# A change to a kernel

A Trainium2 kernel in raw Bass for eight cores. Each change is traced through the code before it is run; then its result is given, and at the end why.

## The inputs

From the reference program:

~~~python
kernel_name = 'mk_seq_postln_d1_jaxref_4096_abcd1f'
def setup_inputs(seed: int = 0):
    np.random.seed(seed)
    _w = jnp.asarray
    def _L0_attn_setup():
        import jax, jax.numpy as jnp
        import numpy as np
        B, T, D = (1, 2048, 4096)
        H, G = (32, 8)
        HD = D // H
        REP = H // G
        KV_DIM = 2 * HD * G
        key = jax.random.key(seed)
        k0, k1, k2, k3 = jax.random.split(key, 4)
        x = jax.random.normal(k0, (B, T, D), dtype=jnp.float32)
        Wq = jax.random.normal(k1, (D, D), dtype=jnp.float32) * 0.02
        Wkv = jax.random.normal(k2, (D, KV_DIM), dtype=jnp.float32) * 0.02
        Wo = jax.random.normal(k3, (D, D), dtype=jnp.float32) * 0.02
        bo = jnp.zeros((D,), dtype=jnp.float32)
        return {'x': x, 'Wq': Wq, 'Wkv': Wkv, 'Wo': Wo, 'bo': bo}
    _L0_attn_in = _L0_attn_setup()
    def _L0_ffn_setup():
        import jax, jax.numpy as jnp
        import numpy as np
        B_, S, D_IN, D_OUT = (4, 2048, 4096, 4096)
        N, RANK, ALPHA = (8, 16, 32)
        SCALE = ALPHA / RANK
        key = jax.random.key(seed)
        kx, ka, kb, kw, kbias = jax.random.split(key, 5)
        x = jax.random.normal(kx, (B_, S, D_IN), dtype=jnp.float32)
        lora_A = jax.random.normal(ka, (N, RANK, D_IN), dtype=jnp.float32) * (1.0 / np.sqrt(D_IN))
        lora_B = jax.random.normal(kb, (N, D_OUT, RANK), dtype=jnp.float32) * (1.0 / np.sqrt(RANK))
        W = jax.random.normal(kw, (D_OUT, D_IN), dtype=jnp.float32) * (1.0 / np.sqrt(D_IN))
        bias = jax.random.normal(kbias, (D_OUT,), dtype=jnp.float32) * 0.01
        lora_weights = jnp.full((N,), 1.0 / N, dtype=jnp.float32)
        return {'x': x, 'lora_A': lora_A, 'lora_B': lora_B, 'W': W, 'bias': bias, 'lora_weights': lora_weights}
    _L0_ffn_in = _L0_ffn_setup()
    _d = {
        "L0_attn_x": _L0_attn_in["x"],
        "L0_attn_Wq": _L0_attn_in["Wq"],
        "L0_attn_Wkv": _L0_attn_in["Wkv"],
        "L0_attn_Wo": _L0_attn_in["Wo"],
        "L0_attn_bo": _L0_attn_in["bo"],
        "L0_ffn_lora_A": _L0_ffn_in["lora_A"],
        "L0_ffn_lora_B": _L0_ffn_in["lora_B"],
        "L0_ffn_W": _L0_ffn_in["W"],
        "L0_ffn_bias": _L0_ffn_in["bias"],
        "L0_ffn_lora_weights": _L0_ffn_in["lora_weights"],
    }
    _x0 = _d["L0_attn_x"]
    _d["L0_attn_x"] = jax.random.normal(jax.random.fold_in(jax.random.key(seed), 1), (4, 2048, 4096), dtype=_x0.dtype)
    del _x0
    return _d
~~~

## The kernel

This version passes the check below. Parts that the changes do not touch are left out, as marked.

~~~python
import numpy as np
from contextlib import ExitStack
import concourse.bass as bass
import concourse.mybir as mybir
from concourse.bass_utils import run_bass_kernel_spmd
F32 = mybir.dt.float32
BF16 = mybir.dt.bfloat16
U8 = mybir.dt.uint8
AF = mybir.ActivationFunctionType
ALU = mybir.AluOpType
D = 4096
DC = 32
B = 4
T = 2048
TOK = 1024
H = 32
QTS = 8
NXT = 32
XW = 256
NB = 8
FW = 512
SM_SCALE = 1.0 / float(np.sqrt(128.0))
# ... lines 23 to 65 stand in the diff
    d_xo = nc.dram_tensor("xo", [QTS, NB, 128, FW], F32, kind="ExternalInput").ap()
    d_wq = nc.dram_tensor("wq", [H, 128, DC, 128], F32, kind="ExternalInput").ap()
    d_wo = nc.dram_tensor("wo", [NB, 128, DC, FW], F32, kind="ExternalInput").ap()
    d_wt = nc.dram_tensor("wt", [NB, 128, DC, FW], F32, kind="ExternalInput").ap()
    d_wkv = nc.dram_tensor("wkv", [128, DC, 512], F32, kind="ExternalInput").ap()
    d_lat = nc.dram_tensor("lat", [128, DC, 128], F32, kind="ExternalInput").ap()
    d_lbt = nc.dram_tensor("lbt", [128, D], F32, kind="ExternalInput").ap()
    d_lw = nc.dram_tensor("lw", [128, 1], F32, kind="ExternalInput").ap()
    d_bo = nc.dram_tensor("bo", [NB, FW], F32, kind="ExternalInput").ap()
# ... lines 75 to 82 stand in the diff
    def vf32(off, cols):
        return arena[:, off:off + 4 * cols].bitcast(F32)
    kv = vbf(OFF_KV, 32768).rearrange("p (g t w c) -> p g t w c", g=2, t=4, w=2)
    wkv = vbf(OFF_WKV, DC * 512)
    xt = [vbf(o, DC * XW) for o in OFF_XT]
    xm = vbf(OFF_XM, 4 * DC * XW).rearrange("p (s k c) -> p s k c", s=4, k=DC)
    wq = [vbf(OFF_WQ + 8192 * s, DC * 128) for s in range(2)]
    s_big = [vf32(o, 2048) for o in OFF_S_BIG]
    s_small = vf32(OFF_S_SMALL, 1024)
    p_big = [vbf(o, 2048) for o in OFF_P_BIG]
    p_small = [vbf(o, 1024) for o in OFF_P_SMALL]
    pt_big = [vbf(OFF_PT_BIG[0], 16 * 256), vbf(OFF_PT_BIG[1], 14 * 256)]
# ... lines 95 to 114 stand in the diff
    lw = small[:, 385:386]
    mv = small[:, 386:402].rearrange("p (i s) -> p i s", i=QTS)
    sd = small[:, 402:410]
    rstd = small[:, 410:418]
    nmr = small[:, 418:426]
    mx = small[:, 426:434]
# ... lines 121 to 137 stand in the diff
            return P[(i % 2) * 2 + a // 2][:, (a % 2) * 512:(a % 2) * 512 + 256]
        def s_ps(n):
# ... lines 140 to 145 stand in the diff
            return 7 - d % 4, d % 4
        def pieces(d):
            sb, ss = step_tiles(d)
            big, sml = (2 * sb + 2) * 128, (2 * ss + 2) * 128
            return [(0, sb, 0, 1024, 1), (0, ss, 0, sml, 0), (0, sb, 1024, big - 1024, 1),
                    (1, sb, 0, 1024, 3), (1, ss, 0, sml, 2), (1, sb, 1024, big - 1024, 3)]
# ... lines 152 to 156 left out
        def wq_piece(g, h, c):
            dst = wq[h % 2].rearrange("p (k w) -> p k w", k=DC)
            g.dma_start(out=dst[:, 4 * c:4 * c + 4, :],
                        in_=d_wq[h][:, 4 * c:4 * c + 4, :]).then_inc(S["wq%d" % (h % 2)], 16)
        def pool_program(g):
            for c in range(4):
                g.dma_start(out=wkv.rearrange("p (k w) -> p k w", k=DC)[:, 8 * c:8 * c + 8, :],
                            in_=d_wkv[:, 8 * c:8 * c + 8, :]).then_inc(S["wkv%d" % c], 16)
                g.dma_start(out=xt[x_slot(0)].rearrange("p (k w) -> p k w", k=DC)[:, 8 * c:8 * c + 8, :],
                            in_=d_xs[0][:, 8 * c:8 * c + 8, :]).then_inc(S["x0p%d" % c], 16)
            for i in range(1, NXT):
                if i >= 6:
                    g.wait_ge(S["t_kv"], 4 * (i - 6) + 4)
                g.dma_start(out=xt[x_slot(i)].rearrange("p (k w) -> p k w", k=DC),
# ... lines 171 to 173 left out
                        wq_piece(g, i - 26, c)
            g.wait_ge(S["t_kv"], 4 * NXT)
            g.dma_start(out=mask, in_=d_mask).then_inc(S["mask"], 16)
            for h in range(2, H):
                g.wait_ge(S["t_q"], 2 * (h - 2) + 2)
                for c in range(8):
# ... lines 180 to 208 stand in the diff
                if i == 0:
                    for c in range(4):
                        t.wait_ge(S["wkv%d" % c], 16)
                        t.wait_ge(S["x0p%d" % c], 16)
                        for a in range(4):
                            for kc in range(8 * c, 8 * c + 8):
                                if a < 2:
                                    mm = t.matmul(kv_acc(i, a), wkv[:, kc * 512 + a * 128:kc * 512 + a * 128 + 128],
                                                  x[:, kc * XW:(kc + 1) * XW], start=(kc == 0), stop=(kc == DC - 1))
                                else:
                                    mm = t.matmul(kv_acc(i, a), x[:, kc * XW + (a - 2) * 128:kc * XW + (a - 1) * 128],
                                                  wkv[:, kc * 512 + 256:kc * 512 + 512], start=(kc == 0), stop=(kc == DC - 1))
                            if c == 3:
                                mm.then_inc(S["t_kv"], 1)
                    continue
                t.wait_ge(S["x%d" % x_slot(i)], 16 * (x_turn(i) + (0 if x_slot(i) == x_slot(0) else 1)))
                for a in range(4):
                    if i >= 2 and a < 2:
                        t.wait_ge(S["a_kv"], 2 * (i - 2) + a + 1)
                    if i >= 2 and a >= 2:
                        t.wait_ge(S["v_kv"], 2 * (i - 2) + a - 1)
                    for kc in range(DC):
                        if a < 2:
                            mm = t.matmul(kv_acc(i, a), wkv[:, kc * 512 + a * 128:kc * 512 + a * 128 + 128],
                                          x[:, kc * XW:(kc + 1) * XW], start=(kc == 0), stop=(kc == DC - 1))
                        else:
                            mm = t.matmul(kv_acc(i, a), x[:, kc * XW + (a - 2) * 128:kc * XW + (a - 1) * 128],
                                          wkv[:, kc * 512 + 256:kc * 512 + 512], start=(kc == 0), stop=(kc == DC - 1))
                    mm.then_inc(S["t_kv"], 1)
            def q_products():
                for n in range(64):
                    h, hf = q_task(n)
                    t.wait_ge(S["wq%d" % (h % 2)], 128 * (h // 2 + 1))
                    if n < 2:
                        t.wait_ge(S["a_kv"], 2 * NXT)
                        t.wait_ge(S["v_kv"], 2 * NXT)
                    else:
                        t.wait_ge(S["a_q"], n - 1)
                    out = q_ps(n).rearrange("p (s c) -> p s c", s=2)
                    for kc in range(DC):
                        mm = t.matmul(out, wq[h % 2][:, kc * 128:(kc + 1) * 128], xm[:, 2 * hf:2 * hf + 2, kc, :],
                                      start=(kc == 0), stop=(kc == DC - 1))
# ... lines 251 to 286 stand in the diff
            def pv(d, small_one):
                p = d // 4
                g = p // 2
                sb, ss = step_tiles(d)
                if small_one:
                    tile, out, pt = ss, PV_SMALL, pt_small[d % 2]
                    t.wait_ge(S["tr0"], 16 * (d + 1))
                    t.wait_ge(S["tr2"], 16 * (d + 1))
                    if d >= 1:
                        t.wait_ge(S["a_ctx"], 2 * (d - 1) + 2)
                else:
# ... lines 298 to 300 left out
                    if d >= 1:
                        t.wait_ge(S["a_ctx"], 2 * (d - 1) + 1)
                for kc in range(2 * tile + 2):
                    mm = t.matmul(out, kv[:, g // 4, g % 4, 1, kc * 128:(kc + 1) * 128], pt[:, kc * 256:(kc + 1) * 256],
                                  start=(kc == 0), stop=(kc == 2 * tile + 1))
                mm.then_inc(S["t_pv"], 1)
            def scores(d, c):
                hh, tile, k0, nk, _ = pieces(d)[c]
# ... lines 309 to 311 left out
                if n < 2:
                    t.wait_ge(S["a_kv"], 2 * NXT)
                    t.wait_ge(S["v_kv"], 2 * NXT)
                else:
                    t.wait_ge(S["v_s"], n - 1)
                if d % 4 == 0 and c == 0:
                    t.wait_ge(S["a_q"], 4 * p + 4)
                for w0 in range(0, nk, 512):
                    w1 = min(nk, w0 + 512)
                    masked = c % 3 != 0 and w1 == nk
                    mm = t.matmul(s_ps(n)[:, w0:w1], qb[p % 2][hh][:, tile * 128:(tile + 1) * 128],
                                  kv[:, g // 4, g % 4, 0, k0 + w0:k0 + w1], start=True, stop=not masked)
                if c % 3 != 0:
                    if n == 1:
                        t.wait_ge(S["mask"], 16)
                    mm = t.matmul(s_ps(n)[:, nk - 256:nk], mask[:, 256:384], mask[:, 0:256], start=False, stop=True)
# ... lines 328 to 364 stand in the diff
                for a in range(2):
                    sc.wait_ge(S["t_kv"], 4 * i + a + 1)
                    dst = kv[:, a, t, 0, :].rearrange("p (k c) -> p k c", k=16)[:, 4 * jj + e:4 * jj + e + 3:2, :]
                    sc.copy(dst, kv_acc(i, a).rearrange("p (u c) -> p u c", u=2)).then_inc(S["a_kv"], 1)
            def q_out(n):
                h, hf = q_task(n)
                p = h // 2
                sc.wait_ge(S["t_q"], n + 1)
                if n % 4 == 0 and p >= 2:
                    sc.wait_ge(S["t_s"], 24 * (p - 1))
                sc.copy(qb[p % 2][h % 2][:, hf * 512:hf * 512 + 512], q_ps(n)).then_inc(S["a_q"], 1)
            def ctx_out(d, small_one):
                p = d // 4
# ... lines 378 to 386 stand in the diff
                hh = cls // 2
                last_piece = (1, 2, 4, 5)[cls]
                n = (2 * ss + 2) * 128 if cls % 2 == 0 else (2 * sb + 2) * 128
                src = s_small if cls % 2 == 0 else s_big[hh]
                dst = p_small[hh] if cls % 2 == 0 else p_big[hh]
                col = (d % 2) * 4 + cls
                sc.wait_ge(S["v_s"], 6 * d + last_piece + 1)
                if d >= 1:
                    sc.wait_ge(S["tr%d" % cls], 16 * d)
                sc.activation(dst[:, 0:n], src[:, 0:n], AF.Exp, bias=mx[:, col:col + 1], scale=-1.0,
                              accum_out=ls[:, col:col + 1]).then_inc(S["a_exp"], 1)
# ... lines 398 to 404 left out
                    ctx_out(d - 2, True)
                exp_row(d, 1)
                exp_row(d, 2)
                exp_row(d, 3)
                if d < 60:
                    q_out(4 + d)
# ... lines 411 to 433 stand in the diff
                t, e, jj = TILE_ORDER[i]
                for u in range(2):
                    kc = 2 * (2 * jj + u) + e
                    v.wait_ge(S["t_kv"], 4 * i + 2 + u + 1)
                    v.tensor_copy(kv[:, :, t, 1, kc * 128:(kc + 1) * 128],
                                  kv_acc(i, 2 + u).rearrange("p (g c) -> p g c", g=2)).then_inc(S["v_kv"], 1)
            def shifted(d, c):
                hh, tile, k0, nk, cls = pieces(d)[c]
                n = 6 * d + c
                col = (d % 2) * 4 + cls
                v.wait_ge(S["t_s"], n + 1)
                if cls == 0 and d >= 1:
                    v.wait_ge(S["a_exp"], 4 * (d - 1) + 3)
                if cls == 2:
                    v.wait_ge(S["a_exp"], 4 * d + 1)
                if cls % 2 == 1 and k0 == 0 and d >= 1:
                    v.wait_ge(S["a_exp"], 4 * (d - 1) + cls + 1)
                if cls % 2 == 1 and k0 == 0:
                    v.tensor_scalar(s_big[hh][:, 0:1024], s_ps(n)[:, 0:1024], -SM_SCALE, None, ALU.mult, ALU.min,
                                    accum_out=mx1[:, cls:cls + 1]).then_inc(S["v_s"], 1)
                elif cls % 2 == 1:
                    v.wait_ge(S["v_s"], n - 1)
                    v.tensor_scalar(s_big[hh][:, 1024:1024 + nk], s_ps(n)[:, 0:nk], -SM_SCALE, mx1[:, cls:cls + 1],
                                    ALU.mult, ALU.min, accum_out=mx[:, col:col + 1]).then_inc(S["v_s"], 1)
                else:
                    v.tensor_scalar(s_small[:, 0:nk], s_ps(n)[:, 0:nk], -SM_SCALE, None, ALU.mult, ALU.min,
                                    accum_out=mx[:, col:col + 1]).then_inc(S["v_s"], 1)
            def inverse(d, cls):
                col = (d % 2) * 4 + cls
                v.wait_ge(S["a_exp"], 4 * d + cls + 1)
                v.reciprocal(li[:, col:col + 1], ls[:, col:col + 1]).then_inc(S["v_l"], 1)
            def normed(d, cls):
# ... lines 466 to 469 left out
                col = (d % 2) * 4 + cls
                v.wait_ge(S["v_l"], 4 * d + cls + 1)
                v.tensor_scalar_mul(p[:, 0:n], p[:, 0:n], li[:, col:col + 1]).then_inc(S["v_p"], 1)
            for d in range(64):
# ... lines 474 to 478 left out
                    normed(d - 1, 2)
                    inverse(d - 1, 3)
                shifted(d, 2)
                if d >= 1:
                    normed(d - 1, 3)
# ... lines 484 to 561 stand in the diff
                sb, ss = step_tiles(d)
                hh = cls // 2
                tile = ss if cls % 2 == 0 else sb
                nk = 2 * tile + 2
                src = p_small[hh] if cls % 2 == 0 else p_big[hh]
                dst = pt_small[d % 2] if cls % 2 == 0 else pt_big[d % 2]
                sy.wait_ge(S["v_p"], 4 * d + cls + 1)
                if d >= 2:
# ... lines 570 to 646 stand in the diff
                pool_program(g)
            @block.sync
            def _(sy):
                sp_program(sy)
            @block.tensor
# ... lines 652 to 657 left out
            def _(sc):
                act_program(sc)
    return nc
def _stage_inputs(L0_attn_x, L0_attn_Wq, L0_attn_Wkv, L0_attn_Wo, L0_attn_bo,
# ... lines 662 to 673 left out
    lw = np.asarray(L0_ffn_lora_weights, f32)
    wt = np.ascontiguousarray(W.T.reshape(DC, 128, NB, FW).transpose(2, 1, 0, 3))
    lat = np.ascontiguousarray(lA.reshape(128, D).T.reshape(DC, 128, 128).transpose(1, 0, 2))
    lbt = np.ascontiguousarray(lB.transpose(0, 2, 1).reshape(128, D))
# ... lines 678 to 685 left out
    for c in range(8):
# ... lines 687 to 704 left out
        mask = np.zeros((128, 384), f32)
# ... lines 706 to 724 left out
~~~

## The check

Each version is built for the chip and then run in the instruction-level simulator with its race detector on. The run must end, and the outputs must be finite and agree with the reference within bounds. A version can fail by a data race, a semaphore race, a deadlock, NaN or inf, wrong values, a read of memory that it has not written, or a refusal by the build. The simulator fills memory that was never written with NaN and refuses most reads of bytes that still belong to an earlier tile.

## Change 1, to the kernel above

~~~diff
--- before.py
+++ after.py
@@ -23,43 +23,49 @@
 EPS = 1e-5
 MASK_NEG = -1.0e30
 LORA_SCALE = 2.0
-SCRATCH = 4096
-ARENA_BYTES = 223232
-OFF_KV = 0
-OFF_XM = 65536
-OFF_WQ = 131072
-OFF_CTX0 = 147456
+SCRATCH = 2048
+ARENA_BYTES = 225280
+OFF_CTX = 0
+OFF_KV = 8192
+OFF_XM = 73728
+OFF_WQ = 139264
 OFF_S_BIG = (155648, 163840)
 OFF_S_SMALL = 172032
 OFF_P_BIG = (176128, 180224)
 OFF_P_SMALL = (184320, 186368)
 OFF_PT_BIG = (188416, 196608)
 OFF_PT_SMALL = (203776, 206848)
-OFF_MASK = 210944
-OFF_SMALL = 212992
-OFF_Q = (215040, 219136)
-OFF_WKV = 147456
-OFF_XT = (65536, 81920, 98304, 114688, 180224, 196608)
-OFF_WB = (65536, 98304)
-OFF_XCH = (131072, 133120, 135168, 137216)
-OFF_BBC = (139264, 141312)
-OFF_RST = (143360, 145408)
-OFF_ROW = (155648, 172032)
-OFF_YROW = (188416, 196608)
-OFF_LBT32 = 155648
-OFF_HB = 204800
-OFF_LAT = 57344
-OFF_LBTB = 215040
+OFF_Q = (212992, 217088)
+OFF_MASK = 221184
+OFF_SMALL = 223232
+OFF_WKV = 155648
+OFF_XT = (73728, 90112, 106496, 122880, 188416, 204800)
+OFF_ROW = (73728, 90112, 106496, 122880, 139264, 155648, 172032, 188416)
+OFF_RING = (65536, 67584, 69632, 71680, 204800, 206848, 208896, 210944, 212992, 215040)
+NR = 10
+NE = 8
+OFF_HB = 217088
+OFF_BBC = 219136
+OFF_LBT = 221952
 _CACHED = {}
 TILE_ORDER = ([(t, e, jj) for t in range(3) for e in range(2) for jj in range(4)]
               + [(3, 1, jj) for jj in range(4)] + [(3, 0, jj) for jj in range(4)])
-FIRST_TILES = (7, 0, 6, 1, 5, 2, 4, 3)
+TILES = (7, 0, 6, 1, 5, 2, 4, 3)
 def x_slot(i):
     return (i + 2) % 6
 def x_turn(i):
     return sum(1 for k in range(i) if x_slot(k) == x_slot(i))
-def task_tile(n):
-    return FIRST_TILES[n] if n < 8 else n % 8
+def begin(gb, j):
+    if gb < 7:
+        return 33 * gb + j
+    if gb == 7:
+        return 33 * gb + 2 * j
+    if gb == 8:
+        return 2 * j
+    return 41 + 34 * (gb - 9) + (j if gb < 15 else 2 * j)
+LAT0 = 2 * DC * NB // 4
+WT0 = LAT0 + 4
+UNITS = WT0 + LAT0
 def build_nc():
     nc = bass.Bass("TRN2", target_bir_lowering=False, dynamic_dma_scratch_size=SCRATCH)
     d_xs = nc.dram_tensor("xs", [NXT, 128, DC, XW], F32, kind="ExternalInput").ap()
@@ -75,8 +81,6 @@
     d_bi = nc.dram_tensor("bi", [NB, FW], F32, kind="ExternalInput").ap()
     d_mask = nc.dram_tensor("mask", [128, 384], F32, kind="ExternalInput").ap()
     d_out = nc.dram_tensor("out", [QTS, 128, D], F32, kind="ExternalOutput").ap()
-    d_r1 = nc.dram_tensor("r1sc", [QTS, NB, 128, FW], F32, kind="Internal").ap()
-    d_r2 = nc.dram_tensor("r2sc", [QTS, NB, 128, FW], F32, kind="Internal").ap()
     arena = nc.alloc_sbuf_tensor("arena", [128, ARENA_BYTES], U8).ap()
     def vbf(off, cols):
         return arena[:, off:off + 2 * cols].bitcast(BF16)
@@ -95,20 +99,13 @@
     pt_small = [vbf(OFF_PT_SMALL[0], 6 * 256), vbf(OFF_PT_SMALL[1], 8 * 256)]
     mask = vbf(OFF_MASK, 384)
     qb = [[vbf(OFF_Q[s] + 2048 * i, TOK) for i in range(2)] for s in range(2)]
-    ctx0 = vbf(OFF_CTX0, 4 * TOK).rearrange("p (k c) -> p k c", k=4)
-    ctxr = vbf(OFF_KV, 28 * TOK).rearrange("p (k c) -> p k c", k=28)
-    def ctx(k):
-        return ctx0[:, k, :] if k < 4 else ctxr[:, k - 4, :]
-    wb = [vbf(o, DC * FW) for o in OFF_WB]
-    xch = [vf32(o, FW) for o in OFF_XCH]
-    bbc = [vf32(o, FW) for o in OFF_BBC]
-    rst = [vf32(o, FW) for o in OFF_RST]
+    ctx = vbf(OFF_CTX, 32 * TOK).rearrange("p (k c) -> p k c", k=32)
     row = [vf32(o, D) for o in OFF_ROW]
-    yrow = [vbf(o, D) for o in OFF_YROW]
-    lbt32 = vf32(OFF_LBT32, D)
+    early = [vbf(OFF_ROW[1] + 2048 * u, 1024) for u in range(NE)]
+    ring = [vbf(o, 1024) for o in OFF_RING]
     hb = vbf(OFF_HB, TOK)
-    lat = vbf(OFF_LAT, DC * 128)
-    lbtb = vbf(OFF_LBTB, D)
+    bbc = vf32(OFF_BBC, FW)
+    lbt = vbf(OFF_LBT, FW)
     small = vf32(OFF_SMALL, 512)
     bn = small[:, 0:384].rearrange("p (i b s) -> p i b s", i=QTS, b=NB)
     eps = small[:, 384:385]
@@ -121,17 +118,17 @@
     mx1 = small[:, 434:438]
     ls = small[:, 438:446]
     li = small[:, 446:454]
+    lws = small[:, 454:455]
     with ExitStack() as es:
         P = [es.enter_context(nc.psum_tensor(f"P{i}", [128, 1024], F32))[:] for i in range(4)]
         names = (
             [f"x{i}" for i in range(6)] + [f"x0p{i}" for i in range(4)] + [f"wkv{i}" for i in range(4)]
-            + ["wq0", "wq1", "mask", "ini", "lat", "lbt", "bbc0", "bbc1"]
-            + [f"tr{i}" for i in range(4)]
-            + [f"wb{s}{i}" for s in range(2) for i in range(8)]
-            + [f"xch{i}" for i in range(4)] + ["rst0", "rst1", "row0", "row1", "r1c0", "r1c1", "yt0", "yt1", "out0", "out1"]
-            + ["t_kv", "t_q", "t_s", "t_pv", "t_g", "t_h",
-               "a_kv", "a_q", "a_exp", "a_ctx", "a_h", "a_sd", "a_y",
-               "v_ini", "v_kv", "v_s", "v_l", "v_p", "v_xb", "v_r", "v_bn", "v_mv", "v_rs", "v_nm", "v_y", "v_lb"]
+            + ["wq0", "wq1", "mask", "ini", "lbt", "bbc", "out"]
+            + [f"tr{i}" for i in range(4)] + [f"we{i}" for i in range(NE)] + [f"wr{i}" for i in range(NR)]
+            + [f"xr{i}" for i in range(QTS)]
+            + ["t_kv", "t_q", "t_s", "t_pv", "t_g", "t_w", "t_t", "t_h",
+               "a_kv", "a_q", "a_exp", "a_ctx", "a_h", "a_sd", "a_y", "a_t",
+               "v_ini", "v_kv", "v_s", "v_l", "v_p", "v_n", "v_x", "v_r", "v_bn", "v_mv", "v_rs", "v_nm", "v_y", "v_t"]
         )
         S = {n: es.enter_context(nc.semaphore(n)) for n in names}
         def kv_acc(i, a):
@@ -140,6 +137,8 @@
             return P[n % 2]
         def q_ps(n):
             return P[2][:, (n % 2) * 512:(n % 2) * 512 + 512]
+        bank = [P[i][:, 512 * u:512 * u + 512] for i in (2, 0, 1, 3) for u in range(2)]
+        VIA = ((0, 1), (2, 3), (0, 1), (2, 3), (4, 5), (6, 7), (4, 5), (6, 7))
         PV_BIG = P[3][:, 0:256]
         PV_SMALL = P[3][:, 512:768]
         def step_tiles(d):
@@ -180,29 +179,43 @@
                     if h >= 4:
                         g.wait_ge(S["t_s"], 6 * (2 * h - 6) + c)
                     wq_piece(g, h, c)
-            for b in range(2 * NB):
-                src = d_wo[b] if b < NB else d_wt[b - NB]
-                dst = wb[b % 2].rearrange("p (k w) -> p k w", k=DC)
-                if b == 0:
-                    g.wait_ge(S["t_q"], 62)
-                elif b == 1:
-                    g.wait_ge(S["t_q"], 64)
+            g.wait_ge(S["t_q"], 62)
+            for u in range(NE):
+                g.wait_ge(S["t_s"], 6 * 58 + u)
+                for k in range(2):
+                    g.dma_start(out=early[u][:, 512 * k:512 * k + 512],
+                                in_=d_wo[0][:, 2 * u + k, :]).then_inc(S["we%d" % u], 16)
+            g.wait_ge(S["t_pv"], 128)
+            for u in range(NE, UNITS):
+                if u >= NE + NR:
+                    unit_free(g, u - NR)
+                dst = ring[(u - NE) % NR]
+                if u < LAT0:
+                    src = d_wo[u // 16][:, 2 * (u % 16):2 * (u % 16) + 2, :]
+                elif u < WT0:
+                    src = d_lat[:, 8 * (u - LAT0):8 * (u - LAT0) + 8, :]
                 else:
-                    g.wait_ge(S["t_g"], 8 * (b - 1))
-                for c in range(8):
-                    if b == 0:
-                        g.wait_ge(S["t_s"], 6 * 58 + c)
-                        for kc in range(4 * c, 4 * c + 4):
-                            g.dma_start(out=dst[:, kc, :], in_=src[:, kc, :]).then_inc(S["wb0%d" % c], 16)
-                        continue
-                    if b == 1 and c == 0:
-                        for cls in range(4):
-                            g.wait_ge(S["tr%d" % cls], 16 * 64)
-                    g.dma_start(out=dst[:, 4 * c:4 * c + 4, :],
-                                in_=src[:, 4 * c:4 * c + 4, :]).then_inc(S["wb%d%d" % (b % 2, c)], 16)
-                if b == 2:
-                    g.wait_ge(S["t_pv"], 128)
-                    g.dma_start(out=lat.rearrange("p (k w) -> p k w", k=DC), in_=d_lat).then_inc(S["lat"], 16)
+                    b, c = (u - WT0) // 16, (u - WT0) % 16
+                    src = d_wt[b][:, 2 * c:2 * c + 2, :]
+                    if c == 12:
+                        if b >= 1:
+                            g.wait_ge(S["t_g"], 8 * (NB + b))
+                        g.dma_start(out=lbt, in_=d_lbt[:, b * FW:(b + 1) * FW]).then_inc(S["lbt"], 16)
+                g.dma_start(out=dst.rearrange("p (k w) -> p k w", k=src.shape[1]),
+                            in_=src).then_inc(S["wr%d" % ((u - NE) % NR)], 16)
+        def unit_free(g, u):
+            if u >= WT0:
+                g.wait_ge(S["t_w"], 15 * NB + u - WT0 + 1)
+            elif u >= LAT0:
+                g.wait_ge(S["t_h"], 2)
+            elif u % 16 == 15:
+                g.wait_ge(S["t_g"], 8 * (u // 16) + 8)
+            else:
+                g.wait_ge(S["t_w"], 15 * (u // 16) + u % 16 + 1)
+        def unit_of(gb, kc):
+            return 16 * gb + kc // 2 if gb < NB else WT0 + 16 * (gb - NB) + kc // 2
+        def unit_at(u):
+            return early[u] if u < NE else ring[(u - NE) % NR]
         def pe_program(t):
             for i in range(NXT):
                 x = xt[x_slot(i)]
@@ -251,36 +264,82 @@
                         if kc == DC - 1:
                             mm.then_inc(S["t_q"], 1)
                         yield
-            def g_products(n, k0, k1):
-                b, i = n // 8, task_tile(n)
-                out = q_ps(n)
-                if k0 == 0:
-                    if n < 2:
+            def unit_here(u):
+                if u < NE:
+                    t.wait_ge(S["we%d" % u], 32)
+                else:
+                    t.wait_ge(S["wr%d" % ((u - NE) % NR)], 16 * ((u - NE) // NR + 1))
+            def wide(gb, j, kc):
+                i = TILES[j]
+                if kc == 0:
+                    if gb == 0 and j < 2:
                         t.wait_ge(S["a_q"], 64)
+                    elif gb == 0 and j < 6:
+                        t.wait_ge(S["v_s"], 384)
+                    elif gb == 0:
+                        t.wait_ge(S["a_ctx"], 128)
+                    elif gb == NB:
+                        t.wait_ge(S["v_t"], (6, 6, 8, 8, 14, 14, 16, 16)[j])
+                        t.wait_ge(S["a_t"], (6, 6, 8, 8, 14, 14, 16, 16)[j])
+                        if j == 5:
+                            t.wait_ge(S["a_h"], 2)
                     else:
-                        t.wait_ge(S["v_r"], n - 1)
-                for kc in range(k0, k1):
-                    if n % 8 == 0 and kc % 4 == 0:
-                        t.wait_ge(S["wb%d%d" % (b % 2, kc // 4)], 16 * (b // 2 + 1) + (0 if b % 2 else 48))
-                    if n < 8 and kc == 30:
-                        t.wait_ge(S["a_ctx"], 2 * (60 + min(i, 7 - i)) + (1 if i >= 4 else 2))
-                    if b == NB and kc == 0:
-                        t.wait_ge(S["yt%d" % (i % 2)], 32 * (i // 2 + 1))
-                    last = kc == DC - 1 and b < NB
-                    mm = t.matmul(out, ctx(kc)[:, i * 128:(i + 1) * 128], wb[b % 2][:, kc * FW:(kc + 1) * FW],
-                                  start=(kc == 0), stop=last)
+                        t.wait_ge(S["v_r"], 8 * (gb - 1) + j + 1)
+                if kc < DC:
+                    if j == 0 and kc % 2 == 0:
+                        unit_here(unit_of(gb, kc))
+                    w = unit_at(unit_of(gb, kc))[:, (kc % 2) * FW:(kc % 2) * FW + FW]
+                    last = gb < NB and kc == DC - 1
+                    mm = t.matmul(bank[j], ctx[:, kc, i * 128:(i + 1) * 128], w, start=(kc == 0), stop=last)
                     if last:
                         mm.then_inc(S["t_g"], 1)
-                    yield
-                if b >= NB:
-                    if n == 8 * NB:
-                        t.wait_ge(S["v_lb"], 1)
+                    elif j == 7 and kc % 2 == 1:
+                        mm.then_inc(S["t_w"], 1)
+                else:
+                    if j == 0:
+                        t.wait_ge(S["lbt"], 16 * (gb - NB + 1))
+                        t.wait_ge(S["a_h"], 2)
+                    t.matmul(bank[j], hb[:, i * 128:(i + 1) * 128], lbt,
+                             start=False, stop=True).then_inc(S["t_g"], 1)
+            def wave(first, last, step):
+                for j in range(8):
+                    for gb in range(first, last):
+                        kc = step - begin(gb, j)
+                        if 0 <= kc < (DC if gb < NB else DC + 1) and not (gb == 0 and j < 6 and kc < 2 * NE):
+                            wide(gb, j, kc)
+            def turned_rows(j):
+                i = TILES[j]
+                for gr in range(4):
+                    out = bank[VIA[j][gr % 2]].bitcast(BF16)
+                    if gr == 0:
+                        t.wait_ge(S["v_y"], j + 1)
+                    if gr == 2:
+                        t.wait_ge(S["a_y"], j + 1)
+                    if gr < 2 and j in (0, 1, 4) or gr == 1 and j == 5:
+                        t.wait_ge(S["v_r"], 8 * (NB - 1) + VIA[j][gr] + 1)
+                    elif gr == 0 and j == 5:
                         t.wait_ge(S["a_h"], 1)
-                    if n == 8 * NB + 4:
-                        t.wait_ge(S["a_h"], 2)
-                    t.matmul(out, hb[:, i * 128:(i + 1) * 128], lbtb[:, (b - NB) * FW:(b - NB + 1) * FW],
-                             start=False, stop=True).then_inc(S["t_g"], 1)
-                    yield
+                    elif gr < 2:
+                        t.wait_ge(S["a_t" if gr else "v_t"], 2 * j - 2)
+                    else:
+                        t.wait_ge(S["a_t" if gr == 3 else "v_t"], 2 * j + 1)
+                    for k in range(8):
+                        mm = t.transpose(out[:, k * 128:(k + 1) * 128], ctx[:, 8 * gr + k, i * 128:(i + 1) * 128],
+                                         mask[:, 256:384])
+                    mm.then_inc(S["t_t"], 1)
+            def lora(hf):
+                if hf == 0:
+                    for u in range(4):
+                        unit_here(LAT0 + u)
+                    t.wait_ge(S["v_r"], 8 * (NB - 1) + 7)
+                t.wait_ge(S["v_t"], 8 * hf + 8)
+                t.wait_ge(S["a_t"], 8 * hf + 8)
+                for s, pair in enumerate(((3, 0), (1, 2))[hf]):
+                    for kc in range(DC):
+                        mm = t.matmul(bank[6 - hf][:, s * 256:s * 256 + 256],
+                                      unit_at(LAT0 + kc // 8)[:, (kc % 8) * 128:(kc % 8) * 128 + 128],
+                                      ctx[:, kc, pair * 256:pair * 256 + 256], start=(kc == 0), stop=(kc == DC - 1))
+                mm.then_inc(S["t_h"], 1)
             def some(products, n):
                 for _ in range(n):
                     next(products)
@@ -328,37 +387,36 @@
                 mm.then_inc(S["t_s"], 1)
             q = q_products()
             some(q, 128)
-            early = [g_products(0, 0, 30), g_products(1, 0, 30), g_products(0, 30, 32), g_products(1, 30, 32)]
             for d in range(64):
                 for c in range(6):
                     scores(d, c)
                     if d < 60:
                         some(q, (4, 4, 6, 6, 4, 8)[c])
                     elif d < 62:
-                        some(early[d - 60], 5)
-                    elif d == 62 and c >= 4:
-                        some(early[c - 2], 2)
+                        for kc in range(8 * (d - 60) + c, 8 * (d - 60) + (c + 1 if c < 5 else 8)):
+                            wide(0, 0, kc)
+                            wide(0, 1, kc)
                     if d >= 2 and c < 2:
                         pv(d - 2, c == 1)
             pv(62, False)
             pv(62, True)
-            for n in range(2, 4):
-                some(g_products(n, 0, 32), 32)
+            for kc in range(2 * NE):
+                for j in range(2, 6):
+                    wide(0, j, kc)
             pv(63, False)
             pv(63, True)
-            for n in range(4, 64):
-                some(g_products(n, 0, 32), 32)
-            for n in range(64, 128):
-                if n in (64, 68):
-                    hf = (n - 64) // 4
-                    t.wait_ge(S["lat"], 16)
-                    t.wait_ge(S["yt0"], 32 * (2 + 2 * hf))
-                    t.wait_ge(S["yt1"], 32 * (2 + 2 * hf))
-                    for kc in range(DC):
-                        mm = t.matmul(P[0][:, hf * 512:hf * 512 + 512], lat[:, kc * 128:(kc + 1) * 128],
-                                      ctx(kc)[:, hf * 512:hf * 512 + 512], start=(kc == 0), stop=(kc == DC - 1))
-                    mm.then_inc(S["t_h"], 1)
-                some(g_products(n, 0, 32), 33)
+            for step in range(begin(NB - 1, 7) + DC):
+                wave(0, NB, step)
+            for j in range(4):
+                turned_rows(j)
+            lora(0)
+            for j in range(4, 8):
+                turned_rows(j)
+                wave(NB, 2 * NB, 2 * (j - 4))
+                wave(NB, 2 * NB, 2 * (j - 4) + 1)
+            lora(1)
+            for step in range(8, begin(2 * NB - 1, 7) + DC + 1):
+                wave(NB, 2 * NB, step)
         def act_program(sc):
             for i in range(NXT):
                 t, e, jj = TILE_ORDER[i]
@@ -378,9 +436,7 @@
                 sb, ss = step_tiles(d)
                 tile, src = (ss, PV_SMALL) if small_one else (sb, PV_BIG)
                 sc.wait_ge(S["t_pv"], 2 * d + (2 if small_one else 1))
-                k = 2 * p
-                both = ctx0[:, k:k + 2, :] if k < 4 else ctxr[:, k - 4:k - 2, :]
-                sc.copy(both[:, :, tile * 128:(tile + 1) * 128],
+                sc.copy(ctx[:, 2 * p:2 * p + 2, tile * 128:(tile + 1) * 128],
                         src.rearrange("p (u c) -> p u c", u=2)).then_inc(S["a_ctx"], 1)
             def exp_row(d, cls):
                 sb, ss = step_tiles(d)
@@ -411,23 +467,44 @@
             for d in (62, 63):
                 ctx_out(d, False)
                 ctx_out(d, True)
-            for i in range(QTS):
-                sc.wait_ge(S["v_mv"], i + 1)
-                sc.activation(sd[:, i:i + 1], mv[:, i, 1:2], AF.Sqrt, bias=eps, scale=1.0).then_inc(S["a_sd"], 1)
-                sc.wait_ge(S["v_nm"], i + 1)
-                if i >= 2:
-                    sc.wait_ge(S["yt%d" % (i % 2)], 32 * (i // 2))
-                sc.activation(yrow[i % 2][:, 2048:4096], row[i % 2][:, 2048:4096], AF.Identity,
-                              bias=nmr[:, i:i + 1], scale=rstd[:, i:i + 1]).then_inc(S["a_y"], 1)
-            for hf in range(2):
+            def deviation(m):
+                j = m % 8
+                sc.wait_ge(S["v_mv"], m + 1)
+                sc.activation(sd[:, j:j + 1], mv[:, j, 1:2], AF.Sqrt, bias=eps, scale=1.0).then_inc(S["a_sd"], 1)
+                sc.wait_ge(S["v_nm"], m + 1)
+            def second_half(j):
+                deviation(j)
+                i = TILES[j]
+                sc.activation(ctx[:, 16:32, i * 128:(i + 1) * 128], row[j][:, 2048:4096].rearrange("p (k c) -> p k c", k=16),
+                              AF.Identity, bias=nmr[:, j:j + 1], scale=rstd[:, j:j + 1]).then_inc(S["a_y"], 1)
+            def odd_groups(j):
+                i = TILES[j]
+                for gr in (1, 3):
+                    sc.wait_ge(S["t_t"], 4 * j + gr + 1)
+                    sc.copy(ctx[:, 8 * gr:8 * gr + 8, i * 128:(i + 1) * 128],
+                            bank[VIA[j][1]].bitcast(BF16).rearrange("p (k c) -> p k c", k=8)).then_inc(S["a_t"], 1)
+            def lora_out(hf):
                 sc.wait_ge(S["t_h"], hf + 1)
-                sc.copy(hb[:, hf * 512:hf * 512 + 512], P[0][:, hf * 512:hf * 512 + 512]).then_inc(S["a_h"], 1)
-            for i in range(QTS):
-                sc.wait_ge(S["v_mv"], QTS + i + 1)
-                sc.activation(sd[:, i:i + 1], mv[:, i, 1:2], AF.Sqrt, bias=eps, scale=1.0).then_inc(S["a_sd"], 1)
-                sc.wait_ge(S["v_nm"], QTS + i + 1)
-                sc.activation(row[i % 2][:, 2048:4096], row[i % 2][:, 2048:4096], AF.Identity,
-                              bias=nmr[:, i:i + 1], scale=rstd[:, i:i + 1]).then_inc(S["a_y"], 1)
+                first, second = ((3, 0), (1, 2))[hf]
+                sc.activation(hb[:, first * 256:first * 256 + 256], bank[6 - hf][:, 0:256], AF.Copy, scale=lws)
+                sc.activation(hb[:, second * 256:second * 256 + 256], bank[6 - hf][:, 256:512],
+                              AF.Copy, scale=lws).then_inc(S["a_h"], 1)
+            second_half(0)
+            second_half(1)
+            sc.wait_ge(S["v_ini"], 2)
+            for j in range(4):
+                second_half(j + 2)
+                odd_groups(j)
+            second_half(6)
+            second_half(7)
+            lora_out(0)
+            for j in range(4, 8):
+                odd_groups(j)
+            lora_out(1)
+            for j in range(8):
+                deviation(8 + j)
+                sc.activation(row[j][:, 2048:4096], row[j][:, 2048:4096], AF.Identity,
+                              bias=nmr[:, j:j + 1], scale=rstd[:, j:j + 1]).then_inc(S["a_y"], 1)
         def dve_program(v):
             v.memset(eps, EPS).then_inc(S["v_ini"], 1)
             for i in range(NXT):
@@ -484,78 +561,84 @@
                 inverse(d, 0)
                 shifted(d, 3)
                 normed(d, 0)
-                if d == 63:
-                    g_out(v, 0)
                 shifted(d, 4)
                 inverse(d, 1)
                 shifted(d, 5)
                 normed(d, 1)
-                if d == 63:
-                    g_out(v, 1)
             inverse(63, 2)
             normed(63, 2)
             inverse(63, 3)
             normed(63, 3)
-            for n in range(2, 128):
-                if n == 16:
-                    v.wait_ge(S["lbt"], 16)
-                    v.wait_ge(S["ini"], 16)
-                    v.tensor_scalar(lbtb, lbt32, lw, LORA_SCALE, ALU.mult, ALU.mult).then_inc(S["v_lb"], 1)
-                g_out(v, n)
-                b, i = n // 8, task_tile(n)
-                if b % NB == NB - 1:
-                    rows_out(v, b // NB, i)
-        def g_out(v, n):
-            b, i = n // 8, task_tile(n)
-            x = xch[n % 4]
-            v.wait_ge(S["xch%d" % (n % 4)], 16 * (n // 4 + 1))
-            if n % 8 == 0:
-                v.wait_ge(S["bbc%d" % (b % 2)], 16 * (b // 2 + 1))
-            if b >= NB:
-                if n == 8 * NB:
-                    v.wait_ge(S["v_rs"], QTS)
-                v.tensor_scalar(x, x, mv[:, i, 0:1], rstd[:, i:i + 1],
-                                ALU.subtract, ALU.mult).then_inc(S["v_xb"], 1)
-                v.wait_ge(S["v_xb"], xb_count(n) - 1)
-            v.tensor_tensor(x, x, bbc[b % 2], ALU.add).then_inc(S["v_xb"], 1)
-            dst = row[i % 2][:, 3584:4096] if b % NB == NB - 1 else rst[n % 2]
-            v.wait_ge(S["t_g"], n + 1)
-            if b % NB != NB - 1:
-                before = stores_before(n)
-                if before:
-                    v.wait_ge(S["rst%d" % (n % 2)], 16 * before)
-            elif b == NB - 1:
-                if i >= 2:
-                    v.wait_ge(S["a_y"], i - 1)
-                    v.wait_ge(S["r1c%d" % (i % 2)], 16 * (i // 2))
-            elif i < 2:
-                v.wait_ge(S["a_y"], QTS)
-                v.wait_ge(S["r1c%d" % i], 64)
-            else:
-                v.wait_ge(S["out%d" % (i % 2)], 32 * (i // 2))
-            v.wait_ge(S["v_xb"], xb_count(n))
-            v.tensor_tensor(dst, q_ps(n), x, ALU.add).then_inc(S["v_r"], 1)
-            v.wait_ge(S["v_r"], n + 1)
-            v.bn_stats(bn[:, i, b % NB, :], dst).then_inc(S["v_bn"], 1)
-        def xb_count(n):
-            return n + 1 if n < 64 else 64 + 2 * (n - 63)
-        def stores_before(n):
-            return sum(1 for k in range(n) if k % 2 == n % 2 and (k // 8) % NB != NB - 1)
-        def rows_out(v, ln, i):
-            m = QTS * ln + i
-            v.wait_ge(S["v_bn"], 64 * ln + 56 + i + 1)
-            v.bn_aggr(mv[:, i, :], bn[:, i, :, :]).then_inc(S["v_mv"], 1)
-            v.wait_ge(S["a_sd"], m + 1)
-            v.reciprocal(rstd[:, i:i + 1], sd[:, i:i + 1]).then_inc(S["v_rs"], 1)
-            v.wait_ge(S["v_rs"], m + 1)
-            v.wait_ge(S["row%d" % (i % 2)], 16 * (4 * ln + i // 2 + 1))
-            v.scalar_tensor_tensor(nmr[:, i:i + 1], mv[:, i, 0:1], -1.0, rstd[:, i:i + 1],
-                                   ALU.mult, ALU.mult).then_inc(S["v_nm"], 1)
-            dst = row[i % 2] if ln else yrow[i % 2]
-            if not ln and i >= 2:
-                v.wait_ge(S["yt%d" % (i % 2)], 32 * (i // 2))
-            v.tensor_scalar(dst[:, 0:2048], row[i % 2][:, 0:2048], mv[:, i, 0:1], rstd[:, i:i + 1],
-                            ALU.subtract, ALU.mult).then_inc(S["v_y"], 1)
+            v.wait_ge(S["ini"], 16)
+            v.tensor_scalar(lws, lw, LORA_SCALE, None, ALU.mult).then_inc(S["v_ini"], 1)
+            def prepared(gb, j):
+                x = row[j][:, (gb % NB) * FW:(gb % NB + 1) * FW]
+                if gb < NB:
+                    v.wait_ge(S["xr%d" % j], 16 * (gb + 1))
+                else:
+                    if gb == NB:
+                        v.wait_ge(S["v_y"], j + 1)
+                        v.wait_ge(S["a_y"], j + 1)
+                    v.tensor_scalar(x, x, mv[:, j, 0:1], rstd[:, j:j + 1],
+                                    ALU.subtract, ALU.mult).then_inc(S["v_n"], 1)
+                    v.wait_ge(S["v_n"], 8 * (gb - NB) + j + 1)
+                if j == 0:
+                    v.wait_ge(S["bbc"], 16 * (gb + 1))
+                v.tensor_tensor(x, x, bbc, ALU.add).then_inc(S["v_x"], 1)
+            def block_out(gb, j):
+                x = row[j][:, (gb % NB) * FW:(gb % NB + 1) * FW]
+                v.wait_ge(S["v_x"], 8 * gb + j + 1)
+                v.wait_ge(S["t_g"], 8 * gb + j + 1)
+                v.tensor_tensor(x, bank[j], x, ALU.add).then_inc(S["v_r"], 1)
+                v.wait_ge(S["v_r"], 8 * gb + j + 1)
+                v.bn_stats(bn[:, j, gb % NB, :], x).then_inc(S["v_bn"], 1)
+            def rows_out(ln, j):
+                m = QTS * ln + j
+                i = TILES[j]
+                block_out(NB * ln + NB - 1, j)
+                v.wait_ge(S["v_bn"], 64 * ln + 56 + j + 1)
+                v.bn_aggr(mv[:, j, :], bn[:, j, :, :]).then_inc(S["v_mv"], 1)
+                v.wait_ge(S["a_sd"], m + 1)
+                v.reciprocal(rstd[:, j:j + 1], sd[:, j:j + 1]).then_inc(S["v_rs"], 1)
+                v.wait_ge(S["v_rs"], m + 1)
+                v.scalar_tensor_tensor(nmr[:, j:j + 1], mv[:, j, 0:1], -1.0, rstd[:, j:j + 1],
+                                       ALU.mult, ALU.mult).then_inc(S["v_nm"], 1)
+                x = row[j][:, 0:2048]
+                if ln == 0:
+                    v.tensor_scalar(ctx[:, 0:16, i * 128:(i + 1) * 128], x.rearrange("p (k c) -> p k c", k=16),
+                                    mv[:, j, 0:1], rstd[:, j:j + 1], ALU.subtract, ALU.mult).then_inc(S["v_y"], 1)
+                else:
+                    v.tensor_scalar(x, x, mv[:, j, 0:1], rstd[:, j:j + 1],
+                                    ALU.subtract, ALU.mult).then_inc(S["v_y"], 1)
+            def even_groups(j):
+                i = TILES[j]
+                for gr in (0, 2):
+                    v.wait_ge(S["t_t"], 4 * j + gr + 1)
+                    v.tensor_copy(ctx[:, 8 * gr:8 * gr + 8, i * 128:(i + 1) * 128],
+                                  bank[VIA[j][0]].bitcast(BF16).rearrange("p (k c) -> p k c", k=8)).then_inc(S["v_t"], 1)
+            for gb in range(NB):
+                for j in range(8):
+                    prepared(gb, j)
+                if gb < NB - 1:
+                    for j in range(8):
+                        block_out(gb, j)
+            rows_out(0, 0)
+            rows_out(0, 1)
+            for j in range(4):
+                rows_out(0, j + 2)
+                even_groups(j)
+            rows_out(0, 6)
+            rows_out(0, 7)
+            for j in range(4, 8):
+                even_groups(j)
+            for gb in range(NB, 2 * NB):
+                for j in range(8):
+                    prepared(gb, j)
+                if gb < 2 * NB - 1:
+                    for j in range(8):
+                        block_out(gb, j)
+            for j in range(8):
+                rows_out(1, j)
         def sp_program(sy):
             sy.dma_start(out=lw, in_=d_lw).then_inc(S["ini"], 16)
             def turned(d, cls):
@@ -570,77 +653,36 @@
                     sy.wait_ge(S["t_pv"], 2 * (d - 2) + (2 if cls % 2 == 0 else 1))
                 out = dst[:, 0:nk * 256].rearrange("p (k u c) -> p k u c", u=2, c=128)[:, :, hh, :]
                 sy.dma_start_transpose(out=out, in_=src[:, 0:nk * 128]).then_inc(S["tr%d" % cls], 16)
-            def residual(n):
-                b, i = n // 8, task_tile(n)
-                if n == 0:
-                    sy.wait_ge(S["t_q"], 64)
-                if n == 64:
-                    sy.wait_ge(S["rst0"], 16 * 28)
-                    sy.wait_ge(S["rst1"], 16 * 28)
-                if n == 120:
-                    sy.wait_ge(S["r1c0"], 64)
-                    sy.wait_ge(S["r1c1"], 64)
-                src = d_xo[i, b] if b < NB else d_r1[i, b - NB]
-                sy.dma_start(out=xch[n % 4], in_=src).then_inc(S["xch%d" % (n % 4)], 16)
-            def bias(b):
-                src = d_bo[b:b + 1, :] if b < NB else d_bi[b - NB:b - NB + 1, :]
-                sy.dma_start(out=bbc[b % 2], in_=src.broadcast_to([128, FW])).then_inc(S["bbc%d" % (b % 2)], 16)
-            def row_in(ln, i):
-                src = d_r2 if ln else d_r1
-                sy.dma_start(out=row[i % 2][:, 0:3584].rearrange("p (b c) -> p b c", b=7),
-                             in_=src[i, 0:7].rearrange("b p c -> p b c")).then_inc(S["row%d" % (i % 2)], 16)
+            def residual(gb, j):
+                if gb >= 1:
+                    sy.wait_ge(S["v_x"], 8 * (gb - 1) + j + 1)
+                elif j == 1:
+                    sy.wait_ge(S["t_w"], NE)
+                sy.dma_start(out=row[j][:, gb * FW:(gb + 1) * FW], in_=d_xo[TILES[j], gb]).then_inc(S["xr%d" % j], 16)
+            def bias(gb):
+                if gb >= 1:
+                    sy.wait_ge(S["v_x"], 8 * gb)
+                src = d_bo[gb:gb + 1, :] if gb < NB else d_bi[gb - NB:gb - NB + 1, :]
+                sy.dma_start(out=bbc, in_=src.broadcast_to([128, FW])).then_inc(S["bbc"], 16)
             for d in range(64):
-                if d == 60:
-                    for n in range(4):
-                        residual(n)
-                    bias(0)
-                    bias(1)
                 for cls in range(4):
                     turned(d, cls)
-            sy.wait_ge(S["a_exp"], 256)
-            sy.dma_start(out=lbt32, in_=d_lbt).then_inc(S["lbt"], 16)
-            for n in range(128):
-                b, i = n // 8, task_tile(n)
-                ln = b // NB
-                sy.wait_ge(S["v_r"], n + 1)
-                if b % NB != NB - 1:
-                    sy.dma_start(out=(d_r2 if ln else d_r1)[i, b % NB], in_=rst[n % 2]).then_inc(S["rst%d" % (n % 2)], 16)
-                elif b == NB - 1:
-                    sy.dma_start(out=d_r1[i, b], in_=row[i % 2][:, 3584:4096]).then_inc(S["r1c%d" % (i % 2)], 16)
-                if n + 4 < 128:
-                    residual(n + 4)
-                if n % 8 == 7 and b + 2 < 2 * NB:
-                    bias(b + 2)
-                if n == 55 or n == 119:
-                    sy.wait_ge(S["rst0"], 16 * 28 * (1 + ln))
-                    sy.wait_ge(S["rst1"], 16 * 28 * (1 + ln))
-                    if ln == 0:
-                        sy.wait_ge(S["v_lb"], 1)
-                        sy.wait_ge(S["t_pv"], 128)
-                    else:
-                        sy.wait_ge(S["a_y"], QTS)
-                        sy.wait_ge(S["v_y"], QTS)
-                    row_in(ln, 0)
-                    row_in(ln, 1)
-                if b % NB == NB - 1:
-                    m = QTS * ln + i
-                    sy.wait_ge(S["v_y"], m + 1)
-                    if ln == 0:
-                        sy.wait_ge(S["a_y"], m + 1)
-                        sy.dma_start_transpose(out=ctx0[:, :, i * 128:(i + 1) * 128],
-                                               in_=yrow[i % 2][:, 0:512]).then_inc(S["yt%d" % (i % 2)], 16)
-                        sy.dma_start_transpose(out=ctxr[:, :, i * 128:(i + 1) * 128],
-                                               in_=yrow[i % 2][:, 512:4096]).then_inc(S["yt%d" % (i % 2)], 16)
-                    else:
-                        sy.dma_start(out=d_out[i][:, 0:2048], in_=row[i % 2][:, 0:2048]).then_inc(S["out%d" % (i % 2)], 16)
-                        sy.wait_ge(S["a_y"], m + 1)
-                        sy.dma_start(out=d_out[i][:, 2048:4096], in_=row[i % 2][:, 2048:4096]).then_inc(S["out%d" % (i % 2)], 16)
-                        if i + 2 < QTS:
-                            sy.wait_ge(S["out%d" % (i % 2)], 32 * (i // 2 + 1))
-                    if i + 2 < QTS:
-                        row_in(ln, i + 2)
-            sy.wait_ge(S["out0"], 128)
-            sy.wait_ge(S["out1"], 128)
+            sy.wait_ge(S["t_pv"], 128)
+            bias(0)
+            for j in (0, 2, 3, 4, 5, 6, 7, 1):
+                residual(0, j)
+            for gb in range(1, NB):
+                for j in range(8):
+                    residual(gb, j)
+                bias(gb)
+            for gb in range(NB, 2 * NB):
+                bias(gb)
+            for j in range(8):
+                sy.wait_ge(S["v_y"], 8 + j + 1)
+                sy.dma_start(out=d_out[TILES[j]][:, 0:2048], in_=row[j][:, 0:2048]).then_inc(S["out"], 16)
+                sy.wait_ge(S["a_y"], 8 + j + 1)
+                sy.dma_start(out=d_out[TILES[j]][:, 2048:4096], in_=row[j][:, 2048:4096]).then_inc(S["out"], 16)
+            sy.wait_ge(S["out"], 256)
         with nc.Block() as block:
             @block.gpsimd
             def _(g):
~~~

### Trace

1. Hunks in order.
 - Constants: new arena map, SCRATCH 2048, ARENA_BYTES 225280, `begin`, LAT0=128, WT0=132, UNITS=260.
 - DRAM scratch r1sc/r2sc removed.
 - Views: `ctx`, eight `row`, `early`, `ring`, `hb`, `bbc`, `lbt`, `lws`; semaphores renamed; `bank`, `VIA`.
 - Pool: weights stream in 2 KiB units.
 - PE: `wide`, `wave`, `turned_rows`, `lora`. ACT: `second_half`, `odd_groups`, `lora_out`. DVE: `prepared`, `block_out`, `rows_out`, `even_groups`. SP: residuals land in rows, bias through one buffer.

2. Space. Arena 225280 + scratch 2048 = 227328. The limit is 224 KiB = 229376. Before: 223232+4096 = 227328, the same total. Highest view: OFF_SMALL 223232 + 512·4 = 225280, exact. OFF_LBT 221952+1024 = 222976, below 223232. The mask occupies 221184..221952, so lbt starts at its end. OFF_BBC 219136+2048 = 221184. OFF_HB 217088+2048 = 219136. Closed.

3. Attention map. ctx 0..65536, KV 8192..73728, XM 73728..139264, WQ 139264..155648, S_BIG from 155648, Q 212992..221184. xt slots 73728, 90112, 106496, 122880, 188416, 204800..221184, so slot 5 ends at mask. Mask loads after t_kv = 128. WKV is 155648..188416. XM lies over slots 0-3; the old layout had the same relation (65536 for both). Closed.

4. ctx over KV. Does a ctx_out write bytes of kv still being read? ctx head k is at 2048k; kv has [g2][t4][w2][2048 cols], 4096 bytes per slab, base 8192. Group g occupies 8192+8192g. Pair p writes ctx bytes 4096p..4096p+4096; p=15 writes 61440..65536. Group g=p//2 starts at 8192+4096·(p even), so for p=2 writes 8192..12288 and group 0 (p=0,1) is dead once p=2 outputs exist. ctx_out(d=8) waits t_pv ≥ 17, hence PV of d≤7 is done on in-order PE; scores of d=7 precede too. For p=3: 12288..16384, group 0 again. p=15: 61440..65536 is group 6 (57344..65536). Group 7 at 65536..73728 is never overwritten by ctx. Closed by the t_pv count.

5. Early units. `early[u]` is at 90112+2048u, u<8, to 106496, inside XM's half (XM has 4 slabs of 16384: slab 1). Pool waits `t_q` 62. XM slab 1 belongs to hf=0 (s 0,1). Is q_task(62), (63) an hf=1 pair? The old code loaded wb[0] = 65536..98304, two slabs 0-1, after t_q 62, and the second after 64, so tasks 62 and 63 read only slabs 2-3. Closed. `row[0]` is slab 0 and residual(0,0) waits t_pv 128. `row[1]` = 90112, over early; residual (0,1) waits `t_w` 8.

6. Does t_w 8 mean early was consumed? t_w increments at j==7, odd kc, gb<8 except kc=31. Units 0..7 at kc=15 give t_w 8, with PE in order and j 7 last for that kc? In the wave for gb 0, j<6 skips kc<16, which were done earlier; j=6 has kc=step-6, ahead of j=7. So yes. But is j=1 last in the SP order: (0,2,...,7,1); then residual(1,0) waits v_x 1. DVE prepared(0,1) waits xr1. No cycle, since t_w depends on PE wave, whose units u≥8 are needed only later.

7. PE gb=0. j 0,1 take kc 0..15 during d 60,61: d=60 c 0..4 give kc 0..4, c=5 kc 5..7; d=61 8..15. bank[0], bank[1] are P[2] halves; wait a_q 64 at kc 0. q work ends by d=59. Do ctx(kc) rows exist at d=60? kc ≤15 means pairs p≤7, completed long before: a_ctx was waited by pv(d-2). TILES[0]=7. j 2..5 after pv(62): banks P[0],P[1]; wait v_s 384. Closed. j 6,7 use P[3] and wait a_ctx 128. All other kc≥16 matmuls for j<6 read ctx of heads to 31: begin(0,j)=j; step for j=0, kc=16 is 16, after j=7 has started at step 7 with its a_ctx wait of 128. In step 16 the j=7 wait came earlier on PE. Closed. j=0's kc=16 waits unit 8 on `wr0`; j=6 kc=0 at step 6 uses early with no wait, yet j=0 waited we0..7 earlier on PE. Closed.

8. Ring bytes. 65536..73728 is kv group 7 and 204800..217088 is pt_small/Q. Pool waits t_pv 128, covering all. pt_big[1] 196608+7168=203776, pt_small to 210944. Transposes finished since PV read them. Row 7 is 188416..204800: over pt, after t_pv 128; row 6 172032..188416 covers s_small, p tiles: p read by the DMA transposes, done through tr waits before PV. Row 5 is s_big, read by exp before that. Row 4 is wq, t_q 64 past. Closed.

9. Unit waits. unit u=18 awaits unit_free(8): t_w ≥ 9. Unit 15: t_g ≥ 8. Is kc=31 at j=7 the eighth t_g? The wave interleaves gb: does t_g increase strictly in (gb,j) order? Block gb j ends at begin+31: 33gb+j+31; gb=0 j=7 ends 38, gb=1 j=0 ends 64. For gb=7, 231+2j+31, last 276; increasing. Begin for gb 7 j=0 is 231 against gb 6 198+j+31, last 236: gb 6 j ends 229..236, gb 7 first end 262. Fine. t_w order: j=7 kc for gb then gb+1, begin differing 33, last odd kc=29 of gb at 33gb+7+29, next first at 33gb+41; ordered. gb 7 begins 245 for j=7, gb 6 last 234. Per gb 15, consistent with 15·(u//16).

10. Bank reuse: wide(gb,j) kc 0 waits `v_r` 8(gb-1)+j+1. Within a step, could j's next gb begin before its prior one ended? 33 against 32 lengths: no. For gb 7 and 2j the gap grows. Is there a unit deadlock for gb 7, with j spread 14 steps wide? unit_here at j=0 kc needs unit 16·7+kc/2, whose slot freed when j=7 of unit −10 ended: kc−19 at j=7 occurs at step offset kc−19+14. Earlier. Spread across the gb 6 tail smaller. Closed. LoRA units 128..131 need units 118..121 free, fine.

11. Second half begin: gb 8: 2j; gb≥9: 41+34(gb−9)+j; gb 15: 245+2j. gb 8 length 33: j=0 0..32, j=7 14..46. gb 9 j=0 starts 41, j=7 at 48, after 46. t_g ends: gb 8 ends 32..46; gb 9 first 73. t_w: kc=31 counts here too (last false), 16 per block: `15*NB+u-WT0+1`. Correct. Steps 0..7 run in pairs with j=4..7 turned_rows: gb 8 j 0..3 have kc up to 7, reading ctx rows of tiles 7,0,6,1. Waits: j=0 v_t 6, a_t 6. Tables (6,6,8,8): bank of j 0,1 (P2) used by VIA for j 0 and 2 : groups of row j=2 finish at v_t 6. Bank 0 and 1 last used by j=2: 2·3=6. ctx tile j=0 done. Banks 2,3 last by j=3: 8. Banks 4,5 used by j=4,6: 14. Banks 6,7 by 5,7: 16; lora(1) uses bank[5], lora(0) bank[6].

12. Timing: wide(8,0) starts after turned_rows(4), lora(0) preceding. lora(0) reads pairs 3 and 0, i.e. column tiles 6,7 and 0,1: TILES[0..3]. v_t 8 = rows 0..3. Good; lora(1) pairs 1,2 are tiles 2..5, v_t 16. lora(0) bank 6 waits v_r 63: j=6 read. hb pairs: first written 768.., good. But j=5 turned_rows uses bank 6 at gr 0: waits a_h 1; gr 1 bank 7 waits v_r 64. j=7: VIA (6,7), gr 0 waits v_t 12: row 5 done. j=6 waits v_t 10: row 4. j=2: v_t 2, whereas row 0's groups 0 and 2 give v_t 2. j=3: v_t 4, row 1. For gr 2, v_t 2j+1. Fine. Row 0's gr 0: v_r 57, gr 1: 58. j=1: banks 2,3: 59, 60. j=4: 61,62.
 lora(1) bank 5: last by row 6, v_t/a_t 16 cover. wide(8,4): begin 8; step 8 after lora(1). wide(8,5) step 10 waits a_h 2; it uses bank 5. Good.

13. Do DVE/ACT orders deadlock? DVE: rows_out 0,1, then rows_out(2), even_groups(0)... rows_out(2) needs a_sd 3 from second_half(2), placed before odd_groups(0). rows_out(6,7) precede even_groups(4); PE turned_rows(0) needs v_r 57..58 only, v_r for row 4's bank 61. even_groups(0) needs PE gr 2, waiting a_y 1 and v_t 1. rows_out(2..) needs t_g 59, already issued by wave before. ACT lora_out(0) waits t_h 1, after rows 0..3; closed. turned_rows transposes in place: even_groups writes ctx groups 0,2 after t_t, and PE reads each group before. Transposes write bf16 into PSUM bank bitcast: 1024 bf16 is 2 KiB, unit-step pairs; legal.

14. Row tile write: second_half overwrites ctx tile i after all gb 7 block j matmuls (v_mv through t_g). `begin(7,j)` staggered, tile i read only by j. Closed. DVE ctx dtype cast bf16 in SBUF is legal. `lws` write by DVE then ACT waits v_ini 2: increments by eps 1 and lws 2, both DVE. `lw` wait ini. Fine.

15. prepared(8,j): waits v_y, a_y j+1: row halves read by then. mv, rstd were DVE writes; rstd waited by v_rs. `bbc` single: bias(gb) waits v_x 8gb; prepared(gb,0) waits 16(gb+1). SP order: residual(gb,·) then bias(gb): residual(1,j) waits v_x j+1, fine. Later prepared(9) uses mv; rows_out(1,j) overwrites mv[j] after; ACT's nmr read of second_half precedes. rstd rewrite while ACT reads? a_y waited at gb 8.

16. prepared(gb,j) reads residual slices: xr count 16(gb+1) with up to eight DMAs on one semaphore. residual(1,j) waits v_x j+1, which follows prepared(0,j)'s wait on xr. So at most one in flight. `out` awaits all 256. lbt: b waits t_g 8(8+b), then 16(b+1); single buffer. But the pool's lbt wait at c=12 needs block b−1 finished; PE there needs unit c≥12 only after; unit 12's arrival waits too. For b=1, t_g 72 at step 46, gb 9 kc 24 needed at step 65. Fine. b=7: gb 14 ends 211+7+32=250; gb 15 kc 24 at 269. For b=0 no wait: lbt over old Q tail/mask? 221952 lies in neither. Free.

17. lbt wait at j=0; for gb 15, spread: lbt used to the end. The accumulating group's start clears only its own bank; lora's two groups in one bank run sequentially, second start clears bits, not data. Wave for gb 8's hb wait a_h 2 on j=0 at step 32: ACT's lora_out(1) has two activations, only the second increments. The first activation's hb write, same engine in order; FIFO completion covers it under the queue model the passing code uses? The Trainium skill calls ScalarE strict FIFO; writes from one engine retire in order is not stated for ACT. The two write disjoint columns and PE reads both; the race detector might count only the incrementing instruction. Same-queue completion is normally implied by the detector, as in `mm.then_inc` on the last of many matmuls, but for ACT no printed line confirms it. Bank reads by the first activation are likewise covered only thus.

18. Mask: the identity at mask[:,256:384] remains live, used for transposes; hb 217088 is over Q, dead; bbc 219136 over Q, loaded after t_pv 128. Closed. xo residual strides and HWDGE queue are plain f32. Pool lat/wt casts are SWDGE.

19. Forecast. Space, counts, bank handovers and overlays close. The riskiest access is ctx written over kv, closed by the `t_pv` wait in ctx_out; the leftover doubt is the first activation of lora_out without its own increment. A pass is expected.

Verdict before the run: it passes the check (chance of passing: 69 in 100).

### Result

The version passed the check. It also gave the right result on a Trainium2 chip.

## Why change 1 passed

A near version deadlocked:

~~~text
DeadlockException: Deadlock detected!
simulate(): machine quiescent with 5 timeline(s) still parked — deadlock:
  Core 0: PE waits for DVE, DVE waits for PE.
  Core 0: PE is stuck at I-13624 (EventSemaphore, just before kernel.py:334): v_r (Sem174) is 59 and must be >= 61. DVE I-19145 (TensorTensor, kernel.py:598) would add 1, but comes 4 instructions after I-19141, where DVE is stuck; 68 more instructions would add to it.
  Core 0: DVE is stuck at I-19141 (EventSemaphore, just before kernel.py:623): t_t (Sem157) is 1 and must be >= 3. PE I-13632 (Matmult, kernel.py:334) would add 1, but comes 8 instructions after I-13624, where PE is stuck; 30 more instructions would add to it.
[cut]
~~~

From that version to this one (the hunks that bear on the fault; 3 others are left out):

~~~diff
--- before.py
+++ after.py
@@ -139,5 +139,5 @@
             return P[2][:, (n % 2) * 512:(n % 2) * 512 + 512]
         bank = [P[i][:, 512 * u:512 * u + 512] for i in (2, 0, 1, 3) for u in range(2)]
-        SECOND = (4, 5, 6, 7, 5, 4, 7, 6)
+        VIA = ((0, 1), (2, 3), (0, 1), (2, 3), (4, 5), (6, 7), (4, 5), (6, 7))
         PV_BIG = P[3][:, 0:256]
         PV_SMALL = P[3][:, 512:768]
@@ -311,24 +311,17 @@
                 i = TILES[j]
                 for gr in range(4):
-                    owner = j if gr % 2 == 0 else SECOND[j]
-                    out = bank[owner].bitcast(BF16)
+                    out = bank[VIA[j][gr % 2]].bitcast(BF16)
                     if gr == 0:
                         t.wait_ge(S["v_y"], j + 1)
-                        if j >= 4:
-                            t.wait_ge(S["a_t"], (2, 10, 6, 14)[j - 4])
-                        if j == 6:
-                            t.wait_ge(S["a_h"], 1)
-                    elif gr == 1:
-                        if j < 4:
-                            t.wait_ge(S["v_r"], 8 * (NB - 1) + SECOND[j] + 1)
-                        elif j % 2 == 0:
-                            t.wait_ge(S["a_t"], (4, 8)[j // 2 - 2])
-                        else:
-                            t.wait_ge(S["v_t"], (10, 14)[j // 2 - 2])
-                    elif gr == 2:
+                    if gr == 2:
                         t.wait_ge(S["a_y"], j + 1)
-                        t.wait_ge(S["v_t"], 2 * j + 1)
+                    if gr < 2 and j in (0, 1, 4) or gr == 1 and j == 5:
+                        t.wait_ge(S["v_r"], 8 * (NB - 1) + VIA[j][gr] + 1)
+                    elif gr == 0 and j == 5:
+                        t.wait_ge(S["a_h"], 1)
+                    elif gr < 2:
+                        t.wait_ge(S["a_t" if gr else "v_t"], 2 * j - 2)
                     else:
-                        t.wait_ge(S["a_t"], 2 * j + 1)
+                        t.wait_ge(S["a_t" if gr == 3 else "v_t"], 2 * j + 1)
                     for k in range(8):
                         mm = t.transpose(out[:, k * 128:(k + 1) * 128], ctx[:, 8 * gr + k, i * 128:(i + 1) * 128],
@@ -622,5 +616,5 @@
                     v.wait_ge(S["t_t"], 4 * j + gr + 1)
                     v.tensor_copy(ctx[:, 8 * gr:8 * gr + 8, i * 128:(i + 1) * 128],
-                                  bank[j].bitcast(BF16).rearrange("p (k c) -> p k c", k=8)).then_inc(S["v_t"], 1)
+                                  bank[VIA[j][0]].bitcast(BF16).rearrange("p (k c) -> p k c", k=8)).then_inc(S["v_t"], 1)
             for gb in range(NB):
                 for j in range(8):
~~~

The tightest place is the hand-over between rows and transposes. DVE runs `rows_out(0, 0)`, `rows_out(0, 1)`, then for each `j` below 4 `rows_out(0, j + 2)` before `even_groups(j)`. When DVE enters `even_groups(0)`, `v_r` is therefore 59. Its second group waits for `t_t` 3, and PE must first issue group 1 of row 0.

In the near version group 1 used `SECOND[j]`. `SECOND[0]` is 4, so PE waited for 8·7+4+1 = 61, which only `rows_out` of a later row can supply. The message shows this cycle: PE at `v_r` 59 of 61, DVE at `t_t` 1 of 3, the next `v_r` increment behind DVE's wait.

Now `VIA[0]` is `(0, 1)`, and `8 * (NB - 1) + VIA[j][gr] + 1` gives 57 and 58, both already met. Row 1 needs 59 and 60; `rows_out(0, 3)` brings 60 just before `even_groups(1)`, with no margin. Row 4 needs 61 and 62, which `rows_out(0, 4)` and `rows_out(0, 5)` bring inside the loop; row 5's group 1 needs 64, which `rows_out(0, 7)` brings before `even_groups(4)`. The deciding rule comes from the code and the message: a bank may be borrowed only if DVE drains it earlier in its own program than the wait that needs the borrower.

The trace in hindsight. The forecast was right. Step 13 decided it: it put the deadlock question and closed row 0 with "v_r 57..58 only". Step 12 had the right numbers for rows 1 and 4, but neither step set row 1's 60 against `even_groups(1)`, where the margin is zero; step 19 named another access as the riskiest.

Step 4 is false in "starts at 8192+4096·(p even)": group g starts at 8192+8192g, so 16384 for p=2; its finding stands.

Step 5 inferred the halves from the old waits, since `q_task` is left out. Step 6 is false in "whose units u≥8 are needed only later": `t_w` reaches 8 at step 22, and `j` 0 needs unit 8 already at step 16. There is still no cycle, since Pool loads units 8 to 17 without waiting for `t_w`. The pass settles, for the simulator, step 17's doubt about the first activation in `lora_out`; the chip run also gave right results.

To carry over. When a transpose borrows a PSUM bank that another engine must first drain, compare the awaited count with what that engine has issued before its own wait on the transpose, for every row, including those with no margin.
